# A change to a kernel

A Trainium2 kernel in raw Bass for eight cores. Each change is traced through the code before it is run; then its result is given, and at the end why.

## The inputs

From the reference program:

~~~python
kernel_name = 'mk_recurrent_d1_jaxref_1024_ef04f1'
~~~

The reference program's inputs, by name, type and shape, before any split over the cores:

~~~text
L0_attn_x: float32 [16, 2048, 1024]
L0_attn_norm1_w: float32 [1024]
L0_attn_norm2_w: float32 [1024]
L0_attn_dw_kernel: float32 [1024, 1, 4]
L0_attn_dw_bias: float32 [1024]
L0_attn_pw_w: float32 [1024, 1024]
L0_attn_pw_b: float32 [1024]
L0_attn_x_proj_w: float32 [160, 64]
L0_attn_dt_proj_w: float32 [64, 64]
L0_attn_dt_proj_b: float32 [64]
L0_attn_A_log: float32 [16, 48]
L0_attn_out_proj_w: float32 [1024, 1024]
L0_attn_out_proj_b: float32 [1024]
L0_attn_gate_w: float32 [2048, 1024]
L0_attn_up_w: float32 [2048, 1024]
L0_attn_down_w: float32 [1024, 2048]
L0_ffn_weight: float32 [1024, 1024]
L0_ffn_bias: float32 [1024]
~~~

## The kernel

This version passes the check below. Parts that the changes do not touch are left out, as marked.

~~~python
import contextlib
import numpy as np
import ml_dtypes
import concourse.bass as bass
import concourse.mybir as mybir
from concourse.ap import AP
from concourse.bass_utils import run_bass_kernel_spmd
F32 = mybir.dt.float32
BF16 = mybir.dt.bfloat16
AF = mybir.ActivationFunctionType
ALU = mybir.AluOpType
bf = ml_dtypes.bfloat16
BC, L, D = 2, 2048, 1024
H, DH, DS, DI = 16, 64, 48, 2048
NT = 6
TN = 1024
TS = 512
NC = BC * L // TN
# ... lines 19 to 36 left out
def build():
# ... lines 38 to 55 left out
    dint = lambda n, s, dt: nc.dram_tensor(n, s, dt, kind="Internal").ap()
    g_pw = dint("g_pw", [8, 128, 1024], BF16)
    g_op = dint("g_op", [8, 128, 1024], BF16)
    g_gu = dint("g_gu", [16, 128, 2048], BF16)
    g_dn = dint("g_dn", [8, 128, 2048], BF16)
    g_fq = dint("g_fq", [8, 128, 1024], BF16)
    g_dtw = dint("g_dtw", [8, 128, 1024], BF16)
    g_bcw = dint("g_bcw", [12, 128, 1024], BF16)
    g_dt = dint("g_dt", [NC, DH, H, TN], F32)
    g_du = dint("g_du", [NC, DH, H, TN], BF16)
    g_y = dint("g_y", [NC, 8, 128, TN], BF16)
# ... lines 67 to 72 stand in the diff
    wb = sbt("wb", [128, 2 * 3 * TN], BF16)
    hb = sbt("hb", [128, 3 * TN])
    mb = sbt("mb", [128, 4 * TN], BF16)
    bcl = sbt("bcl", [128, 24 * TN], BF16)
    cy = sbt("cy", [128, NJ])
    ysb = sbt("ysb", [128, TN], BF16)
# ... lines 79 to 82 left out
    wst = sbt("wst", [128, 4 * 2048], BF16)
    kdb = sbt("kdb", [128, 2 * 512])
    idf = sbt("idf", [128, 128])
# ... lines 86 to 100 left out
    py = nc.alloc_psum_tensor("py", [128, TN], F32)
    pg = nc.alloc_psum_tensor("pg", [128, 2 * 512], F32)
    def sl(t, c0, n, r0=0, rows=128):
        w = t.shape[1]
        return AP(t, r0 * w + c0, [[w, rows], [1, n]])
    def FA(c0, n=512):
        return sl(fa, c0, n)
    def BA(c0, n=512):
        return sl(ba, c0, n)
    def bank(q, n=512):
        return sl(pg, (q % 2) * 512, n)
    def col(c):
        return sl(cols, c, 1)
    C_PWB, C_DWK, C_DWB, C_N1, C_N2, C_OB, C_FB, C_DTB, C_A = (
# ... lines 115 to 130 left out
    def HXQ(n, c0=0, m=1024):
        return sl(mb, 1024 + c0, m) if n % 2 else BA(XQS + c0, m)
# ... lines 133 to 136 left out
    X1, A2, B2, C2, D2, E2, F2, G2, LNR, XSC = (
        0, 4096, 5120, 6144, 7168, 8192, 9216, 10240, 11264, 11776)
    Y_, XQ, H2, MID = 0, 0, 4096, 8192
# ... lines 140 to 150 stand in the diff
        START[ph] = max(pos, at)
        pos = START[ph] + LEN[ph[0]]
    def n_before(kind, ph):
# ... lines 154 to 160 stand in the diff
        skip = 24 if ph in (("F", 0), ("F", 1)) else 0
        Q0[ph], W0[ph] = nq - skip, nw
        LOAD_USE += [Q0[ph] + o for o in USES[ph[0]]]
# ... lines 164 to 181 stand in the diff
    def nat_at(step, n):
        return len(NATS) * (n - 1) + NATS.index(step) + 1
    def mixed(k):
        if k < 16:
            return ("dt" if k % 2 == 0 else "bc"), k // 2
# ... lines 187 to 202 stand in the diff
        return sl(bcl, 12288 + k * 512, 512) if v else BA(MID + k * 512)
    def TXSC(v):
        return sl(hb, 1024, 512) if v else FA(XSC)
# ... lines 206 to 212 stand in the diff
        return sl(pa, TN + (i % 2) * 512, 512)
    def uf_bank(i):
        return sl(py, (i % 2) * 512, 512)
    def done(e, q):
        e.wait_ge(s["ev%d" % (q % 2)], q // 2 + 1)
    def all_done(e, q):
        if q:
            e.wait_ge(s["ev0"], (q + 1) // 2)
        if q > 1:
            e.wait_ge(s["ev1"], q // 2)
# ... lines 223 to 244 left out
    def q_load(q, k, src, c0, n):
        if k >= 4:
            q.wait_ge(s["mm"], LOAD_USE[k - 4] + 1)
        q.dma_start(out=sl(wst, w_slot(k) + c0, n), in_=src
                    ).then_inc(s["ws%d" % (k % 4)], 16)
    def q_setup(q):
        for dst, src in ((cols, cols_in), (sel, t_sel), (idb, t_idb),
                         (idf, t_idf), (mask, t_mask)):
            q.dma_start(out=dst.ap(), in_=src).then_inc(s["c_ld"], 16)
        q.dma_start(out=sl(hb, 0, 1280), in_=xpR_in).then_inc(s["xp_ld"], 16)
# ... lines 255 to 317 left out
    def q_front(q, u):
        b, t0 = u // 4, (u % 4) * TS
        ph = ("F", u)
        w0 = W0[ph]
# ... lines 322 to 366 left out
    def q_rest(q, u):
        ph = ("F", u)
        w0 = W0[ph]
# ... lines 370 to 399 left out
    def q_out(q, u):
# ... lines 401 to 403 left out
        w0 = W0[ph]
# ... lines 405 to 415 left out
        q.wait_ge(s["xq_st"], 16 * 4 * (uf - 2))
        q.wait_ge(s["xsc_st0"], 16 * 2 * (uf - 2))
        q.wait_ge(s["xsc_st1"], 16 * 2 * (uf - 2))
        q.wait_ge(s["y_st"], 16 * 8 * (c + 1))
# ... lines 420 to 429 left out
        for o in range(8):
# ... lines 431 to 435 left out
            q.dma_start(out=FA(A2 + (o % 2) * 512), in_=g_xn[u, o]
                        ).then_inc(s["xn_ld%d" % (o % 2)], 16)
        yield 20
        q.wait_ge(s["mm"], Q0[ph] + 8)
# ... lines 440 to 449 left out
        for o in range(2):
            done(q, Q0[ph] + 6 + o)
            q.dma_start(out=FA(A2 + o * 512),
                        in_=xT_in[b, o * 128:(o + 1) * 128, t0:t0 + TS]
                        ).then_inc(s["xt_ld%d" % o], 16)
# ... lines 455 to 463 left out
    def q_out_store(q, u, b, t0, o):
        q.wait_ge(s["o_add"], 8 * u + o + 1)
        q.dma_start(out=out_t[b, o * 128:(o + 1) * 128, t0:t0 + TS],
                    in_=FA(G2 + (o % 2) * 512)
                    ).then_inc(s["o_st%d" % (o % 2)], 16)
        if o + 2 < 8:
            q.dma_start(out=FA(A2 + (o % 2) * 512),
# ... lines 471 to 544 stand in the diff
            dt_stored(q, 2 * c + 2)
        if dd >= 3:
            q.wait_ge(s["exp"], 6 * (dd - 2))
            q.wait_ge(s["w"], 2 * (dd - 2))
        q.dma_start(out=sl(dtr, (dd % 3) * TN, TN),
                    in_=AP(g_dt.tensor, (c * DH + d) * H * TN,
                           [[0, 8], [TN, 16], [1, TN]])
                    ).then_inc(s["rdt%d" % (dd % 3)], 16)
        q.dma_start(out=sl(dur, (dd % 3) * TN, TN),
                    in_=AP(g_du.tensor, (c * DH + d) * H * TN,
                           [[0, 8], [TN, 16], [1, TN]])
                    ).then_inc(s["rdu%d" % (dd % 3)], 16)
    def q_ystore(q, blk):
        q.wait_ge(s["y_ev"], 2 * blk + 2)
        q.dma_start(out=g_y[blk // 8, blk % 8], in_=ysb.ap()
                    ).then_inc(s["y_st"], 16)
    def sync_program(q):
        q_setup(q)
        in_order(q_head(q), (RT(0, d) for d in q_rest(q, 0)),
                 (RT(1, d) for d in q_rest(q, 1)))
# ... lines 565 to 571 stand in the diff
            if J % 48 == 6 and J > 6:
                q_ystore(q, J // 48 - 1)
            advance(bg, J)
        q_tail(q)
# ... lines 576 to 581 stand in the diff
            self.due = None
    def chain(make):
# ... lines 584 to 595 left out
    def t_free(t, q):
        if q >= 2:
            t.wait_ge(s["ev%d" % (q % 2)], q // 2)
# ... lines 599 to 609 left out
        q0 = Q0[("P", 0)]
# ... lines 611 to 655 left out
    def t_front(t, u):
        q0 = Q0[("F", u)]
        w0 = W0[("F", u)]
# ... lines 659 to 694 left out
    def t_rest(t, u):
        q0 = Q0[("F", u)]
        w0 = W0[("F", u)]
# ... lines 698 to 741 left out
    def t_out(t, u):
        q0 = Q0[("O", u)]
        w0 = W0[("O", u)]
        for o in range(8):
# ... lines 746 to 755 left out
            t.wait_ge(s["xn_ld%d" % (o % 2)], 16 * (n // 2 + 1))
# ... lines 757 to 770 left out
        for o in range(16):
            yield MD + 5 * o // 2 + 1
            w = w0 + 8 + o
            t.wait_ge(s["ws%d" % (w % 4)], 16 * (w // 4 + 1))
# ... lines 775 to 787 left out
        for o in range(8):
            yield DN + 7 * o // 2
            q, w = q0 + 41 + 2 * o, w0 + 24 + 2 * o
            t.wait_ge(s["ws%d" % (w % 4)], 16 * (w // 4 + 1))
            t_free(t, q)
            for k in range(16):
                if o == 0:
                    done(t, q0 + 10 + 2 * k)
                t.matmul(out=bank(q), lhsT=sl(wst, w_slot(w) + k * 128, 128),
                         rhs=BA(MID + k * 512), start=(k == 0), stop=False)
            t.matmul(out=bank(q), lhsT=id2.ap(), rhs=FA(X1 + o * 512),
# ... lines 799 to 802 left out
            t.wait_ge(s["ws%d" % (w % 4)], 16 * (w // 4 + 1))
            t_free(t, q)
            for k in range(8):
                ins = t.matmul(out=bank(q),
                               lhsT=sl(wst, w_slot(w) + k * 128, 128),
# ... lines 808 to 829 stand in the diff
            if o == 0:
                t.wait_ge(s["scan"], NT_ALL)
            ins = t.matmul(out=rms_bank(v), lhsT=ones.ap(), rhs=TSQ(v, o),
                           start=(o == 0), stop=(o == 7))
            if o < 7:
# ... lines 835 to 841 stand in the diff
        for k in range(8):
            if o == 0:
                t.wait_ge(s["th2"], 8 * v + k + 1)
            ins = t.matmul(out=gd_bank(i),
                           lhsT=sl(wst, w_slot(w) + k * 128, 128),
                           rhs=TH2(v, k), start=(k == 0), stop=(k == 7))
        ins.then_inc(s["mm"], 1)
        if i >= 2:
            t.wait_ge(s["tmid"], i - 1)
        for k in range(8):
            ins = t.matmul(out=uf_bank(i),
                           lhsT=sl(wst, w_slot(w) + 1024 + k * 128, 128),
# ... lines 854 to 860 stand in the diff
        else:
# ... lines 862 to 884 stand in the diff
            t_tail_out(t, 0, o)
        for o in range(4):
            t_tail_out(t, 1, o)
# ... lines 888 to 900 stand in the diff
        t.wait_ge(s["m"], J + 1)
        for hf in range(2):
            if first and J:
                t.wait_ge(s["y_ev"], 2 * (J // 48) - 1 + hf)
# ... lines 905 to 908 left out
    def tensor_program(t):
        t.wait_ge(s["c_ld"], 80)
        t.wait_ge(s["consts"], 8)
        t_expand(t)
# ... lines 913 to 919 stand in the diff
            if J >= 4:
                t_y(t, J - 4)
        t_tail(t)
    def a_expand(a):
# ... lines 924 to 926 left out
        for k in range(8):
            a.wait_ge(s["r_mm"], k + 1)
            a.activation(out=FA(R0 + k * 64, 64),
                         in_=sl(pg, (k % 2) * 512, 64), func=AF.Copy
                         ).then_inc(s["r_ev"], 1)
        a.wait_ge(s["consts"], 8)
    def a_prep(a):
        q0 = Q0[("P", 0)]
        for o in range(8):
            yield 3 * o + 11
            for hf in range(2):
# ... lines 938 to 941 left out
                a.activation(out=BA((o % 2) * 1024 + hf * 512), in_=bank(q),
                             func=AF.Copy).then_inc(s["ev%d" % (q % 2)], 1)
# ... lines 944 to 946 left out
    def a_head(a):
# ... lines 948 to 954 left out
        for n in range(9):
# ... lines 956 to 963 left out
            if n < 8:
                yield 8 * n + 1.7
                if n == 0:
                    a.activation(out=AP(fa, VT, [[FA_N, 128], [VW, 8], [1, 3]]),
                                 in_=zer.ap().rearrange("p (a b) -> p a b", a=8),
                                 func=AF.Copy).then_inc(s["hh"], 1)
# ... lines 970 to 987 left out
            if n < 8:
                yield 8 * n + 3.2
                step(n, 1, nc_(n, 3), nc_(n, 2), AF.Ln, scale=1.0 / D,
                     bias=sl(cst, 2, 1))
# ... lines 992 to 999 left out
            if n < 8:
# ... lines 1001 to 1003 left out
                step(n, 5, nc_(n, 8), nc_(n, 7), AF.Ln, scale=1.0 / D,
                     bias=sl(kcst, 0, 1))
                step(n, 6, nc_(n, 9), nc_(n, 8), AF.Exp, scale=-0.5)
    def a_front(a, u):
        ph = ("F", u)
        q0 = Q0[ph]
# ... lines 1010 to 1013 left out
        def xq(i):
# ... lines 1015 to 1024 left out
            a.activation(out=BA(QB, 1024), in_=FA(QF, 1024), func=AF.Identity,
                         bias=sl(cst, 1, 1)).then_inc(s["axq"], 1)
# ... lines 1027 to 1036 left out
        for i in range(4):
# ... lines 1038 to 1078 left out
            a.activation(out=X, in_=X, func=AF.Identity, scale=nc_(i, 4),
                         bias=nc_(i, 5)).then_inc(s["a_nat"], 1)
# ... lines 1081 to 1117 left out
    def a_rest(a, u):
        q0 = Q0[("F", u)]
# ... lines 1120 to 1131 left out
        for o in range(8):
# ... lines 1133 to 1137 left out
            a.activation(out=BA(UC + o * 512), in_=bank(q), func=AF.Identity,
                         bias=col(C_DWB + o)).then_inc(s["ev%d" % (q % 2)], 1)
# ... lines 1140 to 1150 left out
        for o in range(8):
# ... lines 1152 to 1161 left out
            a.activation(out=FA(XH + o * 512), in_=bank(q), func=AF.Identity,
                         bias=col(C_PWB + o)).then_inc(s["xh"], 1)
            a.activation(out=BA(XHB + o * 512), in_=bank(q), func=AF.Identity,
                         bias=col(C_PWB + o)).then_inc(s["ev%d" % (q % 2)], 1)
        for k in range(20):
# ... lines 1167 to 1188 left out
            a.activation(out=sa, in_=bank(q), func=AF.Abs,
                         bias=col(C_DTB + i)).then_inc(s["sp"], 1)
# ... lines 1191 to 1194 left out
            a.activation(out=sr, in_=bank(q), func=AF.Relu,
                         bias=col(C_DTB + i)
                         ).then_inc(s["ev%d" % (q % 2)], 1)
# ... lines 1198 to 1201 left out
    def a_out(a, u):
        q0 = Q0[("O", u)]
        for o in range(8):
# ... lines 1205 to 1207 left out
            a.activation(out=FA(X1 + o * 512), in_=bank(q), func=AF.Identity,
                         bias=col(C_OB + o)).then_inc(s["ev%d" % (q % 2)], 1)
# ... lines 1210 to 1219 left out
        a.activation(out=FA(LNR), in_=bank(q), func=AF.Ln, bias=sl(kcst, 0, 1)
                     ).then_inc(s["rms"], 1)
        a.wait_ge(s["rms"], 2 * u + 1)
        a.activation(out=bank(q), in_=FA(LNR), func=AF.Exp, scale=-0.5
                     ).then_inc(s["rms"], 1)
# ... lines 1225 to 1232 left out
        for o in range(8):
# ... lines 1234 to 1238 left out
            a.activation(out=FA(D2 + (o % 2) * 512), in_=bank(q), func=AF.Copy,
                         scale=0.5).then_inc(s["ev%d" % (q % 2)], 1)
            yield DN + 7 * o // 2 + 4
            done(a, q0 + 42 + 2 * o)
            a.activation(out=FA(C2 + (o % 2) * 512),
                         in_=FA(B2 + (o % 2) * 512), func=AF.Tanh,
                         scale=sl(hws, o, 1), bias=sl(hfb, o, 1)
                         ).then_inc(s["zt"], 1)
            a.activation(out=FA(E2 + (o % 2) * 512),
# ... lines 1248 to 1260 stand in the diff
        a.wait_ge(s["mm"], TQ["rms", v, 0] + 1)
        a.activation(out=TLNR(v), in_=rms_bank(v), func=AF.Ln,
                     bias=sl(kcst, 0, 1)).then_inc(s["trms"], 1)
        a.wait_ge(s["trms"], 2 * v + 1)
# ... lines 1265 to 1278 stand in the diff
        a.activation(out=FA(E2 + (j % 2) * 512), in_=FA(B2 + (j % 2) * 512),
                     func=AF.Silu, scale=sl(hws, o, 1), bias=col(C_FB + o)
                     ).then_inc(s["tz"], 1)
    def a_tail(a):
        a_tail_sq(a, 0)
# ... lines 1284 to 1293 stand in the diff
            a.wait_ge(s["rdt%d" % (dd % 3)], 16 * (dd // 3 + 1))
        if J >= 2:
            a.wait_ge(s["scan"], J - 1)
        a.activation(out=sl(pa, (J % 2) * TN, TN), in_=sl(dtr, (dd % 3) * TN, TN),
                     func=AF.Exp, scale=col(C_A + ti)).then_inc(s["exp"], 1)
    def a_carry(a, J):
        a.wait_ge(s["scan"], J + 1)
        a.activation(out=sl(cy, J % NJ, 1), in_=sl(hb, (J % 3) * TN + TN - 1, 1),
                     func=AF.Copy).then_inc(s["cy"], 1)
    def a_yevac(a, B_):
        a.wait_ge(s["ymm"], 48 * (B_ + 1))
        if B_:
            a.wait_ge(s["y_st"], 16 * B_)
        for hf in range(2):
            a.activation(out=sl(ysb, hf * 512, 512), in_=sl(py, hf * 512, 512),
                         func=AF.Copy).then_inc(s["y_ev"], 1)
    def scalar_program(a):
        a_expand(a)
        in_order(a_head(a), (RT(0, d) + 3.5 for d in a_rest(a, 0)),
# ... lines 1313 to 1319 stand in the diff
                a_carry(a, J - 2)
            if J % 48 == 3 and J > 3:
                a_yevac(a, J // 48 - 1)
            advance(bg, J)
        a_yevac(a, NC * 8 - 1)
        a_tail(a)
    def v_setup(v):
# ... lines 1327 to 1333 left out
        v.tensor_tensor(out=kcol.ap().rearrange("p (a b) -> p a b", a=8),
# ... lines 1335 to 1337 left out
                        op=ALU.mult).then_inc(s["consts"], 1)
        v.tensor_scalar(out=hfb.ap(), in0=sl(cols, C_FB, 8), scalar1=0.5,
                        scalar2=None, op0=ALU.mult).then_inc(s["half"], 1)
        v.tensor_scalar(out=id2.ap(), in0=idf.ap(), scalar1=2.0, scalar2=None,
                        op0=ALU.mult).then_inc(s["consts"], 1)
# ... lines 1343 to 1347 left out
    def v_prep(v):
        for o in range(8):
# ... lines 1350 to 1359 left out
            v.tensor_scalar(out=sl(hws, o, 1), in0=sl(wq, 1, 1), scalar1=0.5,
                            scalar2=None, op0=ALU.mult).then_inc(s["wq"], 1)
# ... lines 1362 to 1364 left out
            v.tensor_scalar(out=w, in0=w, scalar1=sl(wq, 2, 1), scalar2=RND,
                            op0=ALU.mult, op1=ALU.add).then_inc(s["wq"], 1)
            v.wait_ge(s["wq"], 6 * o + 5)
            if o >= 2:
                v.wait_ge(s["mm"], Q0[("P", 0)] + 2 * (o - 1))
# ... lines 1370 to 1429 left out
        q0 = Q0[("F", u)]
# ... lines 1431 to 1464 left out
    def v_out(v, u):
        q0 = Q0[("O", u)]
        q = q0 + 8
        for o in range(8):
# ... lines 1469 to 1475 left out
            else:
                ins.then_inc(s["ev%d" % (q % 2)], 1)
        for o in range(16):
# ... lines 1479 to 1482 left out
            v.scalar_tensor_tensor(out=FA(D2 + (o % 2) * 512),
                                   in0=FA(C2 + (o % 2) * 512), scalar=1.0,
                                   in1=bank(q), op0=ALU.add, op1=ALU.mult
                                   ).then_inc(s["ev%d" % (q % 2)], 1)
# ... lines 1487 to 1489 left out
            v.tensor_tensor(out=BA(MID + o * 512), in0=FA(D2 + (o % 2) * 512),
                            in1=bank(q + 1), op=ALU.mult
                            ).then_inc(s["ev%d" % ((q + 1) % 2)], 1)
        for o in range(10):
            n = 8 * u + o
            if o < 8:
# ... lines 1496 to 1502 left out
                v.tensor_tensor(out=FA(B2 + (o % 2) * 512), in0=bank(q + 1),
                                in1=FA(XSC), op=ALU.mult
                                ).then_inc(s["ev%d" % ((q + 1) % 2)], 1)
# ... lines 1506 to 1509 left out
            if k < 8:
                v.wait_ge(s["zt"], 2 * n + 2)
                v.scalar_tensor_tensor(out=FA(E2 + (k % 2) * 512),
                                       in0=FA(C2 + (k % 2) * 512), scalar=1.0,
                                       in1=FA(E2 + (k % 2) * 512), op0=ALU.add,
                                       op1=ALU.mult).then_inc(s["og"], 1)
            if k:
                p = (k - 1) % 2
                v.wait_ge(s["xt_ld%d" % p], 16 * ((n - 1) // 2 + 1))
                if n >= 3:
                    v.wait_ge(s["o_st%d" % p], 16 * ((n - 1) // 2))
                v.wait_ge(s["og"], 2 * n)
                v.tensor_tensor(out=FA(G2 + p * 512), in0=FA(F2 + p * 512),
                                in1=FA(A2 + p * 512), op=ALU.add
                                ).then_inc(s["o_add"], 1)
            if k < 8:
                v.wait_ge(s["og"], 2 * n + 1)
                done(v, q0 + 41 + 2 * k)
                if k >= 2:
                    v.wait_ge(s["o_add"], n - 1)
                v.tensor_tensor(out=FA(F2 + (k % 2) * 512),
                                in0=FA(E2 + (k % 2) * 512),
                                in1=FA(D2 + (k % 2) * 512), op=ALU.mult
                                ).then_inc(s["og"], 1)
# ... lines 1534 to 1549 stand in the diff
        for o in range(8):
            v.scalar_tensor_tensor(out=TH2(h, o), in0=TX1(h, o),
                                   scalar=col(C_N2 + o), in1=rms_bank(h),
# ... lines 1553 to 1577 stand in the diff
        v.wait_ge(s["tdn"], j + 1)
        v.wait_ge(s["o_add"], n - 1)
        v.tensor_tensor(out=FA(F2 + (j % 2) * 512),
                        in0=FA(E2 + (j % 2) * 512), in1=FA(D2 + (j % 2) * 512),
                        op=ALU.mult).then_inc(s["tf"], 1)
        v.wait_ge(s["xt_ld%d" % (j % 2)], 16 * (n // 2 + 1))
        v.wait_ge(s["o_st%d" % (j % 2)], 16 * (n // 2))
        v.wait_ge(s["tf"], j + 1)
        v.tensor_tensor(out=FA(G2 + (j % 2) * 512), in0=FA(F2 + (j % 2) * 512),
                        in1=FA(A2 + (j % 2) * 512), op=ALU.add
                        ).then_inc(s["o_add"], 1)
# ... lines 1589 to 1601 stand in the diff
                v_tail_sum(v, j - 1)
        v_tail_sum(v, 15)
    def v_w(v, G):
# ... lines 1605 to 1612 left out
        v.tensor_tensor(
# ... lines 1614 to 1617 left out
            op=ALU.mult).then_inc(s["w"], 1)
    def v_scan(v, J):
# ... lines 1620 to 1629 left out
        v.tensor_tensor_scan(
# ... lines 1631 to 1633 left out
            op0=ALU.mult, op1=ALU.add).then_inc(s["scan"], 1)
# ... lines 1635 to 1648 left out
    def vector_program(v):
        v_setup(v)
        in_order(v_head(v), (RT(0, d) for d, _ in v_rest(v, 0)),
# ... lines 1652 to 1658 stand in the diff
            if J % 3 == 1 and J // 3 + 1 < NT_ALL // 3:
                v_w(v, J // 3 + 1)
# ... lines 1661 to 1665 left out
    def g_cast(g, i):
        if i < 8:
            g.dma_start(out=g_op[i], in_=op_f[i]).then_inc(s["op_cast"], 16)
# ... lines 1669 to 1674 left out
    def g_expand(g):
        g.wait_ge(s["c_ld"], 80)
        g.wait_ge(s["consts"], 8)
        for k in range(8):
            g.wait_ge(s["r_ev"], k + 1)
            g.tensor_tensor(
# ... lines 1681 to 1684 left out
                op=ALU.mult).then_inc(s["e_dt"], 1)
        g.wait_ge(s["xp_ld"], 48)
        for k in range(8):
            g.tensor_tensor(
# ... lines 1689 to 1693 left out
                op=ALU.mult).then_inc(s["e_bc"], 1)
    def g_m(g, J):
# ... lines 1696 to 1701 left out
        g.tensor_tensor(out=sl(mb, (J % 4) * TN, TN),
                        in0=sl(hb, (J % 3) * TN, TN),
                        in1=sl(bcl, ((c % 2) * 12 + 6 + ti) * TN, TN),
                        op=ALU.mult).then_inc(s["m"], 1)
    def gpsimd_program(g):
        g_casts(g)
        g_expand(g)
        for J in range(NT_ALL):
            if J % NJ == 0:
                front_done(g, 2 * (J // NJ) + 2)
            g_m(g, J)
# ... lines 1713 to 1719 stand in the diff
        "c_ld xp_ld consts half a_exp acol r_mm r_ev e_dt e_bc ew_st "
        "pw_cast op_cast gu_cast dn_cast fw_ld0 fw_ld1 wq fq_st0 fq_st1 "
        "mm ev0 ev1 ws0 ws1 ws2 ws3 x_ld0 x_ld1 a_nat vq axq xn_st "
        "xq_st halo xh sp dt du y_ld xn_ld0 xn_ld1 sq sq_mm rms h2 th "
        "xq_ld xsc_ld zt og xt_ld0 xt_ld1 o_add o_st0 o_st1 rdt0 rdt1 rdt2 "
        "rdu0 rdu1 rdu2 exp w scan cy m ymm y_ev y_st xsc_st0 xsc_st1 dt_st0 "
# ... lines 1726 to 1785 left out
~~~

## The check

Each version is built for the chip and then run in the instruction-level simulator with its race detector on. The run must end, and the outputs must be finite and agree with the reference within bounds. A version can fail by a data race, a semaphore race, a deadlock, NaN or inf, wrong values, a read of memory that it has not written, or a refusal by the build. The simulator fills memory that was never written with NaN and refuses most reads of bytes that still belong to an earlier tile.

## Change 1, to the kernel above

~~~diff
--- before.py
+++ after.py
@@ -67,6 +67,7 @@
     g_xn = dint("g_xn", [NS, 8, 128, TS], F32)
     g_xq = dint("g_xq", [NS, 8, 128, TS], BF16)
     g_xsc = dint("g_xsc", [NS, TS], F32)
+    g_z = dint("g_z", [16, 128, TS], F32)
     sbt = lambda n, s, dt=F32: nc.alloc_sbuf_tensor(n, s, dt)
     dtr = sbt("dtr", [128, 3 * TN])
     dur = sbt("dur", [128, 3 * TN], BF16)
@@ -140,11 +141,11 @@
     PLAN = [(("P", 0), 8), (("F", 2), 0), (("F", 3), 0), (("F", 4), 328),
             (("F", 5), 0), (("O", 0), 0), (("O", 1), 0), (("F", 6), 0),
             (("F", 7), 0), (("O", 2), 0), (("O", 3), 0), (("O", 4), 1170),
-            (("O", 5), 0)]
+            (("O", 5), 0), (("T", 0), 0)]
     ORDER = [("F", 0), ("F", 1)] + [ph for ph, _ in PLAN]
-    NPROD = {"F": 60, "O": 57, "P": 16}
-    NLOAD = {"F": 28, "O": 40, "P": 0}
-    LEN = {"F": 100, "O": 116, "P": 44}
+    NPROD = {"F": 60, "O": 57, "P": 16, "T": 32}
+    NLOAD = {"F": 28, "O": 40, "P": 0, "T": 16}
+    LEN = {"F": 100, "O": 116, "P": 44, "T": 106}
     NT_ALL = NC * NJ
     START, pos = {}, 0
     for ph, at in PLAN:
@@ -154,7 +155,8 @@
         return sum(x[0] == kind for x in ORDER[:ORDER.index(ph)])
     USES = {"F": [32 + o for o in range(28)],
             "O": ([o for o in range(8)] + [10 + 2 * o for o in range(16)]
-                  + [41 + o for o in range(16)]), "P": []}
+                  + [41 + o for o in range(16)]), "P": [],
+            "T": [2 * o + 1 for o in range(16)]}
     Q0, W0, LOAD_USE = {}, {}, []
     nq = nw = 0
     for ph in ORDER:
@@ -164,18 +166,21 @@
         nq += NPROD[ph[0]] - skip
         nw += NLOAD[ph[0]]
     QT0 = nq
+    GSEQ = ([(0, o) for o in range(4)] + [(1, o) for o in range(4)]
+            + [(v, o) for o in range(4, 16) for v in range(2)])
+    GI = {x: i for i, x in enumerate(GSEQ)}
     TSEQ = ([("out", 0, o) for o in range(8)]
             + [("out", 1, o) for o in range(4)] + [("rms", 0, 0)]
             + [("out", 1, o) for o in range(4, 8)]
-            + [(k, 0, o) for o in range(2) for k in ("g", "u")]
+            + [(k, v, o) for v, o in GSEQ[:2] for k in ("g", "u")]
             + [("rms", 1, 0)]
-            + [(k, 0, o) for o in range(2, 16) for k in ("g", "u")]
-            + [(k, 1, o) for o in range(16) for k in ("g", "u")]
-            + [(k, v, o) for v in range(2) for o in range(8)
-               for k in ("dn", "ffn")])
+            + [(k, v, o) for v, o in GSEQ[2:] for k in ("g", "u")]
+            + [("dn", v, o) for o in range(8) for v in range(2)])
     TQ = {x: nq + i for i, x in enumerate(TSEQ)}
-    TL = [x for x in TSEQ if x[0] not in ("rms", "g")]
-    TW = {x: nw + i for i, x in enumerate(TL)}
+    TL = ([("out", 1, 7)] + [("u", 1, o) for o in range(16)]
+          + [("dn", 1, o) for o in range(8)])
+    TW = {(x[0], x[2]): nw + i for i, x in enumerate(TL)}
+    W_OUT = TW["out", 7]
     LOAD_USE += [TQ[x] for x in TL]
     NATS = ("sum", "nmu", "sq", "lnv", "rstd", "nmr", "xn", "ms1", "ms2",
             "lr", "r1", "v")
@@ -187,16 +192,12 @@
         return "bc", k - 8
     def w_slot(k):
         return (k % 4) * 2048
-    def TY(v, k):
-        if k == 7:
-            return sl(ysb, v * TS, TS)
-        return sl(bcl, k * 512, 512) if v else BA(Y_ + k * 512)
+    def XP(v, o):
+        return FA((B2 if v else X1) + o * 512)
     def TX1(v, o):
         if v == 0:
             return FA(X1 + o * 512)
         return sl(dtr, o * 512, 512) if o < 6 else sl(hb, (o - 6) * 512, 512)
-    def TXQ(v, k, n=512):
-        return sl(bcl, 4096 + k * 512, n) if v else BA(XQ + k * 512, n)
     def TH2(v, k):
         return sl(bcl, 8192 + k * 512, 512) if v else BA(H2 + k * 512)
     def TMID(v, k):
@@ -206,7 +207,9 @@
     def TLNR(v):
         return sl(hb, 1536, 512) if v else FA(LNR)
     def TSQ(v, o):
-        return FA(F2 + (o % 4) * 512) if v else FA(B2 + o * 512)
+        return FA(F2 + (o % 4) * 512)
+    def TZ(j):
+        return sl(hb, 2048 + (j % 2) * 512, 512)
     def rms_bank(v):
         return sl(pa, v * 512, 512)
     def gd_bank(i):
@@ -471,74 +474,100 @@
                         in_=xT_in[b, (o + 2) * 128:(o + 3) * 128,
                                   t0:t0 + TS]
                         ).then_inc(s["xt_ld%d" % (o % 2)], 16)
+    def q_early(q):
+        q0, w0 = Q0[("T", 0)], W0[("T", 0)]
+        yield -8
+        q.wait_ge(s["mm"], q0)
+        q.wait_ge(s["xq_st"], 16 * 4 * 6)
+        for v in range(2):
+            q.dma_start(out=BA(v * 4096, 4096).rearrange(
+                            "p (a b) -> p a b", a=8),
+                        in_=AP(g_xq.tensor, (6 + v) * 8 * 128 * TS,
+                               [[TS, 128], [128 * TS, 8], [1, TS]])
+                        ).then_inc(s["zq%d" % v], 16)
+        for o in range(4):
+            q_load(q, w0 + o, g_fq[o], 0, 1024)
+        for o in range(8):
+            yield 4 * o + 9
+            for v in range(2):
+                done(q, q0 + 2 * o + v)
+                q.dma_start(out=g_z[2 * o + v], in_=XP(v, o)
+                            ).then_inc(s["z_st"], 16)
+            if o + 4 < 8:
+                q_load(q, w0 + o + 4, g_fq[o + 4], 0, 1024)
+            else:
+                q_load(q, w0 + o + 4, g_op[o - 4], 0, 1024)
+        yield TP - 3
+        q.wait_ge(s["mm"], q0 + 16)
+        q.wait_ge(s["y_st"], 16 * 31)
+        q.wait_ge(s["o_add"], 48)
+        for v in range(2):
+            q.dma_start(out=BA(v * 4096, 3584).rearrange(
+                            "p (a b) -> p a b", a=7),
+                        in_=AP(g_y.tensor, 3 * 8 * 128 * TN + v * TS,
+                               [[TN, 128], [128 * TN, 7], [1, TS]])
+                        ).then_inc(s["ty_ld%d" % v], 16)
+        for i in range(16):
+            o, v = i // 2, i % 2
+            if i >= 2:
+                yield TP + 2 * i - 2
+                q.wait_ge(s["mm"], q0 + 16 + i - 1)
+            q.dma_start(out=FA(A2 + v * 512), in_=g_xn[6 + v, o]
+                        ).then_inc(s["xn_ld%d" % v], 16)
+            if v and 1 <= o <= 4:
+                q_load(q, w0 + 11 + o, g_op[o + 3], 0, 1024)
     def q_tail_xt(q, j):
-        u, o = 6 + j // 8, j % 8
-        q.dma_start(out=FA(A2 + (o % 2) * 512),
+        u, o = 6 + j % 2, j // 2
+        q.dma_start(out=FA(A2 + (j % 2) * 512),
                     in_=xT_in[u // 4, o * 128:(o + 1) * 128,
                               (u % 4) * TS:(u % 4 + 1) * TS]
-                    ).then_inc(s["xt_ld%d" % (o % 2)], 16)
+                    ).then_inc(s["xt_ld%d" % (j % 2)], 16)
+    def q_tail_z(q, j):
+        q.dma_start(out=TZ(j), in_=g_z[j]).then_inc(s["tzl%d" % (j % 2)], 16)
     def q_tail_store(q, j):
-        u, o = 6 + j // 8, j % 8
+        u, o = 6 + j % 2, j // 2
         q.wait_ge(s["o_add"], 48 + j + 1)
         q.dma_start(out=out_t[u // 4, o * 128:(o + 1) * 128,
                               (u % 4) * TS:(u % 4 + 1) * TS],
-                    in_=FA(G2 + (o % 2) * 512)
-                    ).then_inc(s["o_st%d" % (o % 2)], 16)
+                    in_=FA(G2 + (j % 2) * 512)
+                    ).then_inc(s["o_st%d" % (j % 2)], 16)
         if j + 2 < 16:
             q_tail_xt(q, j + 2)
-    def q_tail_xq(q, v):
-        q.dma_start(out=TXQ(v, 0, 4096).rearrange("p (a b) -> p a b", a=8),
-                    in_=AP(g_xq.tensor, (6 + v) * 8 * 128 * TS,
-                           [[TS, 128], [128 * TS, 8], [1, TS]])
-                    ).then_inc(s["txq%d" % v], 16)
-        q.dma_start(out=TXSC(v), in_=AP(g_xsc.tensor, (6 + v) * TS,
+    def q_tail(q):
+        q.wait_ge(s["mm"], LOAD_USE[W_OUT - 4] + 1)
+        q.dma_start(out=sl(wst, w_slot(W_OUT), 1024).rearrange(
+                        "p (a b) -> p a b", a=8),
+                    in_=AP(g_op.tensor, 7 * 128,
+                           [[1024, 128], [128 * 1024, 8], [1, 128]])
+                    ).then_inc(s["ws%d" % (W_OUT % 4)], 16)
+        for o in range(3):
+            q_load(q, TW["u", o], g_gu[o], 0, 2048)
+        q.wait_ge(s["mm"], QT0)
+        q_tail_xt(q, 0)
+        q_tail_xt(q, 1)
+        q.dma_start(out=TXSC(0), in_=AP(g_xsc.tensor, 6 * TS,
                                         [[0, 128], [1, TS]])
-                    ).then_inc(s["txs%d" % v], 16)
-    def q_tail_y(q, v):
-        dst = sl(bcl, 0, 3584) if v else BA(Y_, 3584)
-        q.dma_start(out=dst.rearrange("p (a b) -> p a b", a=7),
-                    in_=AP(g_y.tensor, 3 * 8 * 128 * TN + v * TS,
-                           [[TN, 128], [128 * TN, 7], [1, TS]])
-                    ).then_inc(s["ty_ld%d" % v], 16)
-    def q_tail(q):
+                    ).then_inc(s["txs0"], 16)
+        q.wait_ge(s["z_st"], 256)
+        q.wait_ge(s["m"], NT_ALL)
+        q.dma_start(out=TXSC(1), in_=AP(g_xsc.tensor, 7 * TS,
+                                        [[0, 128], [1, TS]])
+                    ).then_inc(s["txs1"], 16)
+        q_tail_z(q, 0)
+        q_tail_z(q, 1)
+        for o in range(3, 16):
+            q_load(q, TW["u", o], g_gu[o], 0, 2048)
         for o in range(4):
-            q_load(q, TW["out", 0, o], g_op[o], 0, 1024)
-        q.wait_ge(s["mm"], QT0)
-        all_done(q, QT0)
-        q.wait_ge(s["o_add"], 48)
-        q.wait_ge(s["y_st"], 16 * 31)
-        q_tail_y(q, 0)
-        for i in range(16):
-            v, o = i // 8, i % 8
-            if i >= 2:
-                q.wait_ge(s["tx"], i - 1)
-            q.dma_start(out=FA(A2 + (o % 2) * 512), in_=g_xn[6 + v, o]
-                        ).then_inc(s["xn_ld%d" % (o % 2)], 16)
-            if i >= 4:
-                q_load(q, TW["out", v, o], g_op[o], 0, 1024)
-            if i == 3:
-                q.wait_ge(s["m"], NT_ALL)
-                q.wait_ge(s["w"], NT_ALL // 3)
-                q_tail_y(q, 1)
-                q_tail_xq(q, 1)
-        q.wait_ge(s["mm"], TQ["out", 0, 7] + 1)
-        q_tail_xq(q, 0)
-        for o in range(16):
-            q_load(q, TW["u", 0, o], g_gu[o], 0, 2048)
-            if o == 4:
-                q.wait_ge(s["tx"], 16)
-                q_tail_xt(q, 0)
-                q_tail_xt(q, 1)
-        for o in range(16):
-            q_load(q, TW["u", 1, o], g_gu[o], 0, 2048)
+            q_load(q, TW["dn", o], g_dn[o], 0, 2048)
         for j in range(16):
-            v, o = j // 8, j % 8
-            q_load(q, TW["dn", v, o], g_dn[o], 0, 2048)
-            q_load(q, TW["ffn", v, o], g_fq[o], 0, 1024)
-            if j >= 4:
-                q_tail_store(q, j - 4)
-        for j in range(12, 16):
-            q_tail_store(q, j)
+            if j + 2 < 16:
+                q.wait_ge(s["tb"], j + 1)
+                q_tail_z(q, j + 2)
+            if j % 2 and j // 2 + 4 < 8:
+                q_load(q, TW["dn", j // 2 + 4], g_dn[j // 2 + 4], 0, 2048)
+            if j:
+                q_tail_store(q, j - 1)
+        q_tail_store(q, 15)
     def q_rep(q, dd):
         c, d = dd // DH, dd % DH
         if d == 0:
@@ -565,7 +594,7 @@
         q_rep(q, 0)
         q_rep(q, 1)
         bg = chain({"P": lambda u: q_prep(q), "F": lambda u: q_front(q, u),
-                    "O": lambda u: q_out(q, u)})
+                    "O": lambda u: q_out(q, u), "T": lambda u: q_early(q)})
         for J in range(NT_ALL):
             if J % NT == 0 and J // NT + 2 < NC * DH:
                 q_rep(q, J // NT + 2)
@@ -576,6 +605,7 @@
         for i in range(2):
             q.wait_ge(s["o_st%d" % i], 64 * NS)
     MD, DN = 30, 74
+    TP = 74
     class Stage:
         def __init__(self, gen):
             self.gen = gen
@@ -808,22 +838,50 @@
                                rhs=BA(XQ + k * 512), start=(k == 0),
                                stop=(k == 7))
             ins.then_inc(s["mm"], 1)
+    def t_early(t):
+        q0, w0 = Q0[("T", 0)], W0[("T", 0)]
+        for o in range(8):
+            w = w0 + o
+            for v in range(2):
+                yield 4 + 4 * o + 2 * v
+                q = q0 + 2 * o + v
+                if o == 0:
+                    t.wait_ge(s["zq%d" % v], 16)
+                t.wait_ge(s["ws%d" % (w % 4)], 16 * (w // 4 + 1))
+                t_free(t, q)
+                for k in range(8):
+                    ins = t.matmul(out=bank(q),
+                                   lhsT=sl(wst, w_slot(w) + k * 128, 128),
+                                   rhs=BA(v * 4096 + k * 512),
+                                   start=(k == 0), stop=(k == 7))
+                ins.then_inc(s["mm"], 1)
+        for i in range(16):
+            o, v = i // 2, i % 2
+            yield TP + 2 * i
+            q, w = q0 + 16 + i, w0 + 8 + o
+            if o == 0:
+                t.wait_ge(s["ty_ld%d" % v], 16)
+            t.wait_ge(s["ws%d" % (w % 4)], 16 * (w // 4 + 1))
+            t_free(t, q)
+            for k in range(7):
+                t.matmul(out=bank(q), lhsT=sl(wst, w_slot(w) + k * 128, 128),
+                         rhs=BA(v * 4096 + k * 512), start=(k == 0),
+                         stop=False)
+            t.wait_ge(s["xn_ld%d" % v], 16 * ((48 + i) // 2 + 1))
+            t.matmul(out=bank(q), lhsT=idf.ap(), rhs=FA(A2 + v * 512),
+                     start=False, stop=True).then_inc(s["mm"], 1)
     def t_tail_out(t, v, o):
-        i, w = 8 * v + o, TW["out", v, o]
-        if o == 0:
-            t.wait_ge(s["ty_ld%d" % v], 16)
-        t.wait_ge(s["ws%d" % (w % 4)], 16 * (w // 4 + 1))
+        i = 8 * v + o
+        if i == 0:
+            t.wait_ge(s["ws%d" % (W_OUT % 4)], 16 * (W_OUT // 4 + 1))
+            t.wait_ge(s["y_ev"], 2 * NC * 8)
         if i >= 2:
             t.wait_ge(s["tx"], i - 1)
         else:
             all_done(t, QT0)
-        for k in range(8):
-            if i == 0 and k == 7:
-                t.wait_ge(s["y_ev"], 2 * NC * 8)
-            ins = t.matmul(out=bank(i),
-                           lhsT=sl(wst, w_slot(w) + k * 128, 128),
-                           rhs=TY(v, k), start=(k == 0), stop=(k == 7))
-        ins.then_inc(s["mm"], 1)
+        t.matmul(out=bank(i), lhsT=sl(wst, w_slot(W_OUT) + o * 128, 128),
+                 rhs=sl(ysb, v * TS, TS), start=True, stop=True
+                 ).then_inc(s["mm"], 1)
     def t_tail_rms(t, v):
         for o in range(8):
             t.wait_ge(s["tsq"], 8 * v + o + 1)
@@ -835,7 +893,7 @@
                 ins.then_inc(s["tsm"], 1)
         ins.then_inc(s["mm"], 1)
     def t_tail_gu(t, v, o):
-        i, w = 16 * v + o, TW["u", v, o]
+        i, w = GI[v, o], TW["u", o]
         t.wait_ge(s["ws%d" % (w % 4)], 16 * (w // 4 + 1))
         if i >= 2:
             t.wait_ge(s["tg"], i - 1)
@@ -854,7 +912,7 @@
                            rhs=TH2(v, k), start=(k == 0), stop=(k == 7))
         ins.then_inc(s["mm"], 1)
     def t_tail_dn(t, v, o):
-        j, w = 8 * v + o, TW["dn", v, o]
+        j, w = 2 * o + v, TW["dn", o]
         t.wait_ge(s["ws%d" % (w % 4)], 16 * (w // 4 + 1))
         if j >= 2:
             t.wait_ge(s["tdn"], j - 1)
@@ -862,23 +920,10 @@
             t.wait_ge(s["tg"], 31 + j)
         for k in range(16):
             if o == 0:
-                t.wait_ge(s["tmid"], 16 * v + k + 1)
+                t.wait_ge(s["tmid"], GI[v, k] + 1)
             ins = t.matmul(out=gd_bank(j),
                            lhsT=sl(wst, w_slot(w) + k * 128, 128),
                            rhs=TMID(v, k), start=(k == 0), stop=(k == 15))
-        ins.then_inc(s["mm"], 1)
-        w = TW["ffn", v, o]
-        if o == 0:
-            t.wait_ge(s["txq%d" % v], 16)
-        t.wait_ge(s["ws%d" % (w % 4)], 16 * (w // 4 + 1))
-        if j >= 2:
-            t.wait_ge(s["tb"], j - 1)
-        else:
-            t.wait_ge(s["tmid"], 31 + j)
-        for k in range(8):
-            ins = t.matmul(out=uf_bank(j),
-                           lhsT=sl(wst, w_slot(w) + k * 128, 128),
-                           rhs=TXQ(v, k), start=(k == 0), stop=(k == 7))
         ins.then_inc(s["mm"], 1)
     def t_tail(t):
         for o in range(8):
@@ -888,13 +933,13 @@
         t_tail_rms(t, 0)
         for o in range(4, 8):
             t_tail_out(t, 1, o)
-        for o in range(2):
-            t_tail_gu(t, 0, o)
+        for v, o in GSEQ[:2]:
+            t_tail_gu(t, v, o)
         t_tail_rms(t, 1)
-        for i in range(2, 32):
-            t_tail_gu(t, i // 16, i % 16)
+        for v, o in GSEQ[2:]:
+            t_tail_gu(t, v, o)
         for j in range(16):
-            t_tail_dn(t, j // 8, j % 8)
+            t_tail_dn(t, j % 2, j // 2)
     def t_y(t, J):
         d8, ti = (J // NT) % 8, J % NT
         first, last = (d8 == 0 and ti == 0), (d8 == 7 and ti == NT - 1)
@@ -913,7 +958,7 @@
         in_order(t_head(t), (RT(0, d) for d in t_rest(t, 0)),
                  (RT(1, d) for d in t_rest(t, 1)))
         bg = chain({"P": lambda u: t_prep(t), "F": lambda u: t_front(t, u),
-                    "O": lambda u: t_out(t, u)})
+                    "O": lambda u: t_out(t, u), "T": lambda u: t_early(t)})
         for J in range(NT_ALL + 4):
             if J < NT_ALL:
                 advance(bg, J)
@@ -1248,13 +1293,37 @@
                          in_=FA(B2 + (o % 2) * 512), func=AF.Identity,
                          scale=sl(hws, o, 1), bias=sl(hfb, o, 1)
                          ).then_inc(s["zt"], 1)
+    def a_early(a):
+        q0 = Q0[("T", 0)]
+        for i in range(16):
+            q = q0 + i
+            yield 4 + 2 * i + 1
+            a.wait_ge(s["mm"], q + 1)
+            if i == 0:
+                a.wait_ge(s["o_add"], 48)
+            a.activation(out=XP(i % 2, i // 2), in_=bank(q), func=AF.Copy
+                         ).then_inc(s["ev%d" % (q % 2)], 1)
+        for i in range(16):
+            q = q0 + 16 + i
+            yield TP + 2 * i + 1
+            a.wait_ge(s["mm"], q + 1)
+            if i == 0:
+                a.wait_ge(s["z_st"], 256)
+            a.activation(out=XP(i % 2, i // 2), in_=bank(q), func=AF.Identity,
+                         bias=col(C_OB + i // 2)
+                         ).then_inc(s["ev%d" % (q % 2)], 1)
     def a_tail_sq(a, v):
         for o in range(8):
-            a.wait_ge(s["tx"], 8 * v + o + 1)
-            if o == 0:
+            i = 8 * v + o
+            a.wait_ge(s["tx"], i + 1)
+            if i == 0:
                 a.wait_ge(s["o_add"], 48)
-            if v and o >= 4:
-                a.wait_ge(s["tsm"], 7 + o - 3)
+                for p in range(2):
+                    a.wait_ge(s["o_st%d" % p], 64 * 6)
+            if i == 11:
+                a.wait_ge(s["mm"], TQ["rms", 0, 0] + 1)
+            elif i >= 4:
+                a.wait_ge(s["tsm"], 7 * ((i - 4) // 8) + (i - 4) % 8 + 1)
             a.activation(out=TSQ(v, o), in_=TX1(v, o), func=AF.Square
                          ).then_inc(s["tsq"], 1)
     def a_tail_rms(a, v):
@@ -1265,14 +1334,16 @@
         a.activation(out=rms_bank(v), in_=TLNR(v), func=AF.Exp, scale=-0.5
                      ).then_inc(s["trms"], 1)
     def a_tail_gate(a, v, o):
-        i = 16 * v + o
+        i = GI[v, o]
         a.wait_ge(s["mm"], TQ["g", v, o] + 1)
+        if i == 0:
+            a.wait_ge(s["tx"], 16)
         if i >= 2:
             a.wait_ge(s["tmid"], i - 1)
         a.activation(out=FA(C2 + (i % 2) * 512), in_=gd_bank(i), func=AF.Silu
                      ).then_inc(s["tg"], 1)
-    def a_tail_z(a, v, o):
-        j = 8 * v + o
+    def a_tail_z(a, j):
+        o = j // 2
         a.wait_ge(s["tb"], j + 1)
         if j >= 2:
             a.wait_ge(s["tf"], j - 1)
@@ -1284,10 +1355,10 @@
         a_tail_rms(a, 0)
         a_tail_sq(a, 1)
         a_tail_rms(a, 1)
-        for i in range(32):
-            a_tail_gate(a, i // 16, i % 16)
+        for v, o in GSEQ:
+            a_tail_gate(a, v, o)
         for j in range(16):
-            a_tail_z(a, j // 8, j % 8)
+            a_tail_z(a, j)
     def a_exp(a, J):
         dd, ti = J // NT, J % NT
         if ti == 0:
@@ -1313,7 +1384,7 @@
                  (RT(1, d) + 3.5 for d in a_rest(a, 1)))
         a.wait_ge(s["acol"], 1)
         bg = chain({"P": lambda u: a_prep(a), "F": lambda u: a_front(a, u),
-                    "O": lambda u: a_out(a, u)})
+                    "O": lambda u: a_out(a, u), "T": lambda u: a_early(a)})
         for J in range(NT_ALL):
             a_exp(a, J)
             if J >= 2 and ((J - 2) // NJ) % 2 == 0:
@@ -1534,16 +1605,11 @@
     def v_tail_x1(v, h, o):
         i = 8 * h + o
         v.wait_ge(s["mm"], TQ["out", h, o] + 1)
-        if i == 0:
-            v.wait_ge(s["o_add"], 48)
         if i == 8:
             v.wait_ge(s["exp"], NT_ALL)
             v.wait_ge(s["m"], NT_ALL)
-        v.wait_ge(s["xn_ld%d" % (o % 2)], 16 * ((48 + i) // 2 + 1))
-        v.scalar_tensor_tensor(out=TX1(h, o), in0=bank(i),
-                               scalar=col(C_OB + o),
-                               in1=FA(A2 + (o % 2) * 512), op0=ALU.add,
-                               op1=ALU.add).then_inc(s["tx"], 1)
+        v.tensor_tensor(out=TX1(h, o), in0=bank(i), in1=XP(h, o), op=ALU.add
+                        ).then_inc(s["tx"], 1)
     def v_tail_h2(v, h):
         v.wait_ge(s["trms"], 2 * h + 2)
         v.wait_ge(s["tx"], 8 * h + 8)
@@ -1553,25 +1619,25 @@
                                    op0=ALU.mult, op1=ALU.mult
                                    ).then_inc(s["th2"], 1)
     def v_tail_mid(v, h, o):
-        i = 16 * h + o
+        i = GI[h, o]
         v.wait_ge(s["tg"], i + 1)
         v.wait_ge(s["mm"], TQ["u", h, o] + 1)
         v.tensor_tensor(out=TMID(h, o), in0=FA(C2 + (i % 2) * 512),
                         in1=uf_bank(i), op=ALU.mult).then_inc(s["tmid"], 1)
     def v_tail_dn(v, j):
-        h, o = j // 8, j % 8
+        h, o = j % 2, j // 2
+        v.wait_ge(s["txs%d" % h], 16)
+        v.wait_ge(s["tzl%d" % h], 16 * (j // 2 + 1))
+        if j >= 2:
+            v.wait_ge(s["tz"], j - 1)
+        v.scalar_tensor_tensor(out=FA(B2 + h * 512), in0=TZ(j),
+                               scalar=2.0, in1=TXSC(h), op0=ALU.mult,
+                               op1=ALU.mult).then_inc(s["tb"], 1)
         v.wait_ge(s["mm"], TQ["dn", h, o] + 1)
         if j >= 2:
             v.wait_ge(s["tf"], j - 1)
-        v.tensor_tensor(out=FA(D2 + (j % 2) * 512), in0=gd_bank(j),
+        v.tensor_tensor(out=FA(D2 + h * 512), in0=gd_bank(j),
                         in1=TX1(h, o), op=ALU.add).then_inc(s["tdn"], 1)
-        v.wait_ge(s["mm"], TQ["ffn", h, o] + 1)
-        v.wait_ge(s["txs%d" % h], 16)
-        if j >= 2:
-            v.wait_ge(s["tz"], j - 1)
-        v.scalar_tensor_tensor(out=FA(B2 + (j % 2) * 512), in0=uf_bank(j),
-                               scalar=2.0, in1=TXSC(h), op0=ALU.mult,
-                               op1=ALU.mult).then_inc(s["tb"], 1)
     def v_tail_sum(v, j):
         n = 48 + j
         v.wait_ge(s["tz"], j + 1)
@@ -1589,13 +1655,12 @@
     def v_tail(v):
         for i in range(16):
             v_tail_x1(v, i // 8, i % 8)
-            if i == 12:
-                v_tail_h2(v, 0)
-        for o in range(2):
-            v_tail_mid(v, 0, o)
+        v_tail_h2(v, 0)
+        for h, o in GSEQ[:2]:
+            v_tail_mid(v, h, o)
         v_tail_h2(v, 1)
-        for i in range(2, 32):
-            v_tail_mid(v, i // 16, i % 16)
+        for h, o in GSEQ[2:]:
+            v_tail_mid(v, h, o)
         for j in range(16):
             v_tail_dn(v, j)
             if j:
@@ -1652,7 +1717,7 @@
                  (RT(1, d) for d, _ in v_rest(v, 1)))
         v.wait_ge(s["e_bc"], 8)
         bg = v_chain({"P": lambda u: v_prep(v), "F": lambda u: v_front(v, u),
-                      "O": lambda u: v_out(v, u)})
+                      "O": lambda u: v_out(v, u), "T": lambda u: iter(())})
         v_w(v, 0)
         for J in range(NT_ALL):
             v_advance(bg, min(J + 2, NT_ALL - 1), J % 3 == 1)
@@ -1713,7 +1778,7 @@
             if J < NJ and J % 8 == 4:
                 g_cast(g, J // 8)
     names = (
-        "tx tsq tsm trms th2 tg tmid tdn tb tz tf ty_ld0 ty_ld1 txq0 txq1 "
+        "tx tsq tsm trms th2 tg tmid tdn tb tz tf ty_ld0 ty_ld1 zq0 zq1 z_st tzl0 tzl1 "
         "txs0 txs1 "
         "hx_ld0 hx_ld1 hx_ld2 hv1 hv2 hv3 ha hpe hev hh hxn0 hxn1 hxq0 hxq1 "
         "hxsc0 hxsc1 "
~~~

### Trace

1. Hunks in order:
 - `g_z` is new DRAM, 16×128×512 fp32.
 - PLAN, NPROD, NLOAD, LEN and USES gain phase T (32 products, 16 loads, length 106).
 - GSEQ, TSEQ, TL, TW and W_OUT are new or reordered. `TY` and `TXQ` go; `XP` and `TZ` come; `TSQ` uses F2/G2 only.
 - Sync: new `q_early`; `q_tail` rebuilt.
 - PE: new `t_early`; the tail out product becomes one matmul; the tail ffn products are gone.
 - ACT: new `a_early`; square waits renumbered; gate order follows GSEQ.
 - Vector: x1 adds `XP`; dn reads `TZ`.
 - Semaphores: txq0/1 out; zq0/1, z_st, tzl0/1 in.

2. Does phase T deadlock on sync's own store? Start positions: P 8–52, F2 52, F3 152–252, F4 328, F5 428, O0 528, O1 644, F6 760, F7 860, O2 960, O3 1076, O4 max(1192,1170)=1192, O5 1308, T 1424–1530. `yield TP - 3` falls at 1424+71=1495. There `q.wait_ge(s["y_st"], 16 * 31)` needs the store of block 30, issued when `J % 48 == 6`, so at J=48·31+6=1494, before `advance(bg, J)`. The store precedes the wait by one trip. It needs ACT's yevac at J=1491, which needs ymm 1488; PE issues t_y(1487) at its J=1491, before T's second half at 1498. No cycle. The last due is ACT's 1424+74+30+1=1529, below 1536. The chain code is partly left out; positions rest on START plus the yield.

3. Do weight loads match uses? T loads 0–7 are g_fq[o], used by products 2o and 2o+1; loads 8–15 are g_op[o-8], used by 16+2(o-8) and the next. USES `2 * o + 1` is the last use in both. In `q_early`, o=0 loads w0+4 after `done` of q0+1; o=4 loads w0+8 with g_op[0]; in the second half o=1 loads w0+12 with g_op[4], at o=4 w0+15 with g_op[7]. That is 16 loads. w0+12 waits mm q0+18, reached with xn loads i=0 and 1 already issued. Closed.

4. First-half data. g_xq units 6 and 7 go to BA 0–4095 and 4096–8191 after mm q0, when every earlier product has read them. `xq_st` 16·4·6 covers F2–F7. ACT copies bank(q) to XP: v=0 is FA 0–4095, v=1 is FA 5120–9215, covering B2, C2, D2, E2. Could vector still be reading those for O5? The final o_add follows every og product, and `if i == 0: a.wait_ge(s["o_add"], 48)` precedes the first write. X1's PE reads end by mm. Closed.

5. g_z: `done(q, q0 + 2*o + v)` gates each store of XP(v,o) to g_z[2o+v]. ACT overwrites XP only after z_st 256=16·16, and q_tail reads g_z only after the same total. The Trainium skill's DMA page warns that increments from DMAs in flight can satisfy an intermediate count on a shared semaphore; only the full total is waited on here, so every store has landed.

6. Second half. BA is reloaded after mm q0+16. Seven blocks of 512 make 3584 columns; the offset selects chunk 3 and half v. A2+v·512 receives g_xn[6+v,o]; for i≥2 the mm wait q0+16+i-1 means product i-2 has read that slot. PE waits xn_ld for 16·((48+i)//2+1): i=0 gives 25 increments, i=15 gives 32; the six O units left 24 per parity. Initial A2 writes wait o_add 48. The completion wait for g_xn itself is not printed here; it would stand in the omitted lines of q_out. `n_before` suggests uf=8 there, with xq_st already at 6 units, and nothing printed contradicts it. ACT adds C_OB once; vector no longer adds it. Sum: seven blocks + xn + bias.

7. Tail out. ysb holds block 31 after the final yevac, guarded by y_ev 64. The W_OUT load puts g_op[o,p,896+c] at o·128+c, which is k=7 of each o. `t_tail_out` uses column o·128 with ysb at v·512: the missing eighth block. For i=0,1 `all_done(t, QT0)` frees both banks; later i wait tx i-1. It also orders ACT's XP writes before vector's read through mm. In-place X1 for v=0 is elementwise; one PSUM and one SBUF input are legal. The slot is reused by load u3 (W_OUT+4), whose wait is product out(1,7). The first three u loads wait on T's loads 13–15. Closed.

8. TSQ has four slots over 9216–11263, covering G2; i=0 waits o_st 64·6 per parity. i=4 waits tsm 1, i=10 waits 7, i=11 the rms0 mm, i=12 waits 8, i=15 waits 11. rms0 yields seven tsm and rms1's o=0 gives the eighth. Cycle check: rms1 follows gu(0,0),(0,1) on PE, which need h2(0), which needs all sixteen x1 and trms 2; ACT does rms0 before its second squares, and PE issues out(1,4..7) before gu. The first mids wait for gates after rms1, which does not need mids. No cycle.

9. GSEQ puts (1,o) after (0,o), so `TL` with v=1 is the last use. u4 replaces u0 after (1,0), index 4; index 8 first needs u4. mm order in TSEQ matches the t_tail loops. The gate's C2 overlaps XP(1): `if i == 0` waits tx 16. Closed.

10. hb layout: TX1(1,6..7) 0–1023, TXSC 1024, TLNR 1536, TZ 2048–3071; exactly 3072. Last scan use is cleared by m 1536 before the DMA. a_carry reads hb only for chunks 0 and 2, since `((J - 2) // NJ) % 2 == 0`. bcl no longer takes a DMA, so the dropped w wait matters to vector alone, in its own order after `m`.

11. dn weight j//2+4 at odd j waits dn product j, which for j≥2 needs tdn j-1 from vector. Store j-1 waits sum j-1, which vector runs after v_tail_dn(j), whose TZ came at trip j-2. Sum j needs store j-2, done at trip j-1. xt count 24+j//2+1 matches. Last: j=14 stores 13, j=15 stores 14, then 15. Outputs u=6+j%2, o=j//2 agree everywhere. gd_bank first waits are tg 31 and 32, unchanged, and uf_bank's tail use ends with the mids. No circle.

12. `iter(())` for vector is an empty generator; Stage's handling is left out, and nothing printed makes it fail. All new semaphores are in `names`.

13. No printed fault was found. The riskiest access is the y reload at J=1495, closed by the store at 1494; next is XP(1) sharing B2–E2, closed by o_add 48, z_st 256 and tx 16. The remaining doubt is the omitted scheduler lines and g_xn's completion wait. The forecast is a pass.

Verdict before the run: it passes the check (chance of passing: 80 in 100).

### Result

The version passed the check.

## Why change 1 passed

A near version deadlocked:

~~~text
DeadlockException: Deadlock detected!
simulate(): machine quiescent with 5 timeline(s) still parked — deadlock:
  Core 0: PE waits for SP, SP waits for PE.
  Core 0: PE is stuck at I-16304 (EventSemaphore, just after kernel.py:950): ws0 (Sem159) is 1920 and must be >= 1936. SP I-3268 (DMACopy, kernel.py:538) would add 16, but comes 1 instruction after I-3267, where SP is stuck; 6 more instructions would add to it.
  Core 0: SP is stuck at I-3267 (EventSemaphore, just before kernel.py:538): mm (Sem156) is 814 and must be >= 816. PE I-16308 (Matmult, kernel.py:882) would add 1, but comes 4 instructions after I-16304, where PE is stuck; 97 more instructions would add to it.
[cut]
~~~

From that version to this one:

~~~diff
--- before.py
+++ after.py
@@ -146,5 +146,5 @@
     NPROD = {"F": 60, "O": 57, "P": 16, "T": 32}
     NLOAD = {"F": 28, "O": 40, "P": 0, "T": 16}
-    LEN = {"F": 100, "O": 116, "P": 44, "T": 134}
+    LEN = {"F": 100, "O": 116, "P": 44, "T": 106}
     NT_ALL = NC * NJ
     START, pos = {}, 0
@@ -606,5 +606,5 @@
             q.wait_ge(s["o_st%d" % i], 64 * NS)
     MD, DN = 30, 74
-    TP = 97
+    TP = 74
     class Stage:
         def __init__(self, gen):
~~~

The tightest place is the timing of phase T against the end of the J loops. From the printed `PLAN` and `LEN`, T starts at 1424, and sync, PE and ACT call `advance` only for J below 1536. With `TP = 74`, the last steps fall due at 1526 on sync, 1528 on PE and 1529 on ACT, so all 32 products are issued.

The near version had `TP = 97`. PE's step `yield TP + 2 * i` is then due at 1521+2i, which stays below 1536 only for i = 0 to 7. T's `Q0` is 790, so 16+8 products bring `mm` to 814, exactly the message's value.

`q_tail` begins with `q.wait_ge(s["mm"], LOAD_USE[W_OUT - 4] + 1)`, which is 790+25+1 = 816. That line is where SP is stuck. PE waits for the `W_OUT` load: `W_OUT` is 480, so `ws0` must reach 16·121 = 1936. Each waits for the other. The deciding rule comes from the code's loop bounds, and the message's counts confirm it.

TP also has a floor. `q.wait_ge(s["y_st"], 16 * 31)` needs the store issued at J = 1494, so TP must be at least 73 (not run). `LEN` of T only moves `pos` past the last phase in the printed lines.

On a chip. No chip run of this version is shown, and a pass in the simulator leaves that open.

The trace in hindsight. The forecast was right. Step 2 decided it: it placed T at 1424 and found the last due step, 1529, below 1536, the margin that the near version lacked. It also found the y_st floor, one J before the wait. Steps 2 and 12 rested on the left-out chain and Stage lines, and step 6 guessed `uf` and g_xn's completion wait from left-out lines. The pass settles those doubts for the simulator only.

To carry over. When a phase is appended to the end of such a schedule, add its start to the largest yield on each engine and compare that with the loop's last J, and check the yield in front of each wait whose increments come from the same engine's loop against the J at which they are issued.
